# Startup and pipeline-fill rescheduling: load order, op placement in the ramp steps, and a new fourth ramp step

A Trainium2 kernel in raw Bass for eight cores, reviewed for correctness before it was run.

## The reference

~~~python
import numpy as np
import jax
import jax.numpy as jnp
def _softmax(x, axis=-1):
    return jax.nn.softmax(x, axis=axis)
def _gelu(x):
    return jax.nn.gelu(x, approximate=True)
def _silu(x):
    return jax.nn.silu(x)
def _sigmoid(x):
    return jax.nn.sigmoid(x)
def _layernorm(x, axis=-1, eps=1e-5):
    m = jnp.mean(x, axis=axis, keepdims=True)
    v = jnp.var(x, axis=axis, keepdims=True)
    return (x - m) / jnp.sqrt(v + eps)
def _scatter_add(tgt, idx, src, axis=0):
    return tgt.at[idx].add(src)
def _segment_sum(src, seg, n):
    return jax.ops.segment_sum(src, seg, n)
kernel_name = 'mk_prb_d1_jaxref_1024_024d36'
def setup_inputs(seed: int = 0):
    np.random.seed(seed)
    _w = jnp.asarray
    def _L0_attn_setup():
        import jax, jax.numpy as jnp
        import numpy as np
        B, S, D = (8, 4096, 1024)
        H, DK, DV, L = (8, 64, 64, 256)
        key = jax.random.key(seed)
        ks = jax.random.split(key, 6)
        x = jax.random.normal(ks[0], (B, S, D), dtype=jnp.float32)
        sd = 1.0 / np.sqrt(D)
        Wq = jax.random.normal(ks[1], (D, H * DK), dtype=jnp.float32) * sd
        Wk = jax.random.normal(ks[2], (D, H * DK), dtype=jnp.float32) * sd
        Wv = jax.random.normal(ks[3], (D, H * DV), dtype=jnp.float32) * sd
        betas = jax.random.normal(ks[4], (1, H, 1, DV), dtype=jnp.float32)
        Wo = jax.random.normal(ks[5], (H * DV, D), dtype=jnp.float32) * (1.0 / np.sqrt(H * DV))
        return {'x': x, 'Wq': Wq, 'Wk': Wk, 'Wv': Wv, 'betas': betas, 'Wo': Wo}
    _L0_attn_in = _L0_attn_setup()
    def _L0_ffn_setup():
        import jax, jax.numpy as jnp
        import numpy as np
        INPUT_SIZE = 1024
        OUTPUT_SIZE = 1024
        key = jax.random.key(seed)
        kx, kt, kp, ktn, kpn = jax.random.split(key, 5)
        x = jax.random.normal(kx, (8, 2048, INPUT_SIZE), dtype=jnp.float32)
        theta = jax.random.normal(kt, (INPUT_SIZE, OUTPUT_SIZE), dtype=jnp.float32) * 0.02
        phi = jax.random.normal(kp, (INPUT_SIZE, OUTPUT_SIZE), dtype=jnp.float32) * 0.02
        theta_noise = jax.random.normal(ktn, (INPUT_SIZE, OUTPUT_SIZE), dtype=jnp.float32) * 0.01
        phi_noise = jax.random.normal(kpn, (INPUT_SIZE, OUTPUT_SIZE), dtype=jnp.float32) * 0.01
        return {'x': x, 'theta': theta, 'phi': phi, 'theta_noise': theta_noise, 'phi_noise': phi_noise}
    _L0_ffn_in = _L0_ffn_setup()
    _d = {
        "L0_attn_x": _L0_attn_in["x"],
        "L0_attn_Wq": _L0_attn_in["Wq"],
        "L0_attn_Wk": _L0_attn_in["Wk"],
        "L0_attn_Wv": _L0_attn_in["Wv"],
        "L0_attn_betas": _L0_attn_in["betas"],
        "L0_attn_Wo": _L0_attn_in["Wo"],
        "L0_ffn_theta": _L0_ffn_in["theta"],
        "L0_ffn_phi": _L0_ffn_in["phi"],
        "L0_ffn_theta_noise": _L0_ffn_in["theta_noise"],
        "L0_ffn_phi_noise": _L0_ffn_in["phi_noise"],
    }
    _x0 = _d["L0_attn_x"]
    _d["L0_attn_x"] = jax.random.normal(jax.random.fold_in(jax.random.key(seed), 1), (8, 4096, 1024), dtype=_x0.dtype)
    del _x0
    return _d
def reference(L0_attn_x, L0_attn_Wq, L0_attn_Wk, L0_attn_Wv, L0_attn_betas, L0_attn_Wo, L0_ffn_theta, L0_ffn_phi, L0_ffn_theta_noise, L0_ffn_phi_noise):
    def _L0_attn_ref(x, Wq, Wk, Wv, betas, Wo):
        import jax, jax.numpy as jnp
        import numpy as np
        B, S, D = (8, 4096, 1024)
        H, DK, DV, L = (8, 64, 64, 256)
        b, s, d = x.shape
        n_seq = s // L
        xs = x.reshape(b, n_seq, L, d)
        def proj(W, dh):
            p = xs @ W
            return p.reshape(b, n_seq, L, H, dh).transpose(1, 0, 3, 2, 4)
        q = proj(Wq, DK)
        k = proj(Wk, DK)
        v = proj(Wv, DV)
        scale = 1.0 / np.sqrt(DK)
        gate = jax.nn.sigmoid(betas)
        mem0 = jnp.zeros((b, H, DK, DV), dtype=x.dtype)
        z0 = jnp.ones((b, H, DK, 1), dtype=x.dtype) / DK
        def step(carry, inp):
            mem, z = carry
            q_s, k_s, v_s = inp
            sq = jax.nn.elu(q_s) + 1.0
            att_mem = sq @ mem / (sq @ z)
            sk = jax.nn.elu(k_s) + 1.0
            mem = mem + jnp.einsum('bhlk,bhlv->bhkv', sk, v_s)
            z = z + sk.sum(axis=-2, keepdims=True).transpose(0, 1, 3, 2)
            att_dot = jax.nn.softmax(jnp.einsum('bhik,bhjk->bhij', q_s, k_s) * scale, axis=-1)
            att = att_dot @ v_s
            att = gate * att_mem + (1.0 - gate) * att
            return ((mem, z), att)
        _, outs = jax.lax.scan(step, (mem0, z0), (q, k, v))
        out = outs.transpose(1, 0, 3, 2, 4).reshape(b, s, H * DV)
        return out @ Wo
    def _L0_ffn_ref(x, theta, phi, theta_noise, phi_noise):
        import jax, jax.numpy as jnp
        import numpy as np
        INPUT_SIZE = 1024
        OUTPUT_SIZE = 1024
        real = jnp.einsum('bti,io->bto', x, jnp.cos(theta + theta_noise))
        imag = jnp.einsum('bti,io->bto', x, jnp.sin(phi + phi_noise))
        return jnp.sqrt(real * real + imag * imag)
    x = L0_attn_x
    xn = _layernorm(x, axis=-1)
    x = x + _L0_attn_ref(xn, L0_attn_Wq, L0_attn_Wk, L0_attn_Wv, L0_attn_betas, L0_attn_Wo) + _L0_ffn_ref(xn, L0_ffn_theta, L0_ffn_phi, L0_ffn_theta_noise, L0_ffn_phi_noise)
    return x
~~~

## The kernel before

This version passed the check below.

~~~python
import contextlib
import numpy as np
import ml_dtypes
import concourse.bass as bass
import concourse.mybir as mybir
from concourse.bass_utils import run_bass_kernel_spmd
F32 = mybir.dt.float32
BF16 = mybir.dt.bfloat16
AF = mybir.ActivationFunctionType
ALU = mybir.AluOpType
AX = mybir.AxisListType
NCORE = 8
S, D = 4096, 1024
NSEG = 16
NKT = D // 128
LAG = 2
NXT = LAG + 3
NAT = LAG + 2
PI_2 = float(np.pi / 2)
EPS = 1e-5
class Queue:
    def __init__(self, sem):
        self.sem = sem
        self.count = 0
        self.passed = {}
        self.items = []
    def after(self, *tokens):
        for t in tokens:
            if t is None:
                continue
            sem, value = t
            if self.passed.get(id(sem), 0) < value:
                self.passed[id(sem)] = value
                self.items.append((True, sem, value))
    def put(self, make, sig=False):
        self.items.append((False, make, (self.sem, 1) if sig else None))
        if sig:
            self.count += 1
            return (self.sem, self.count)
        return None
    def dma(self, make, slot):
        slot[1] += 16
        self.items.append((False, make, (slot[0], 16)))
        return (slot[0], slot[1])
    def run(self, eng):
        for is_wait, a, b in self.items:
            if is_wait:
                eng.wait_ge(a, b)
            else:
                li = a(eng)
                if b is not None:
                    li.then_inc(b[0], b[1])
def ci(h):
    return 4 * (h // 4) + 2 * (h % 2) + (h % 4) // 2
def build_nc():
    nc = bass.Bass("TRN2", target_bir_lowering=False)
    x_d = nc.dram_tensor("x", [S, D], F32, kind="ExternalInput").ap()
    wq_d = nc.dram_tensor("wq", [D, 512], F32, kind="ExternalInput").ap()
    wk_d = nc.dram_tensor("wk", [D, 512], F32, kind="ExternalInput").ap()
    wv_d = nc.dram_tensor("wv", [D, 512], F32, kind="ExternalInput").ap()
    wo_d = nc.dram_tensor("wo", [512, D], F32, kind="ExternalInput").ap()
    bet_d = nc.dram_tensor("betas", [1, 512], F32, kind="ExternalInput").ap()
    th_d = nc.dram_tensor("th", [D, D], F32, kind="ExternalInput").ap()
    thn_d = nc.dram_tensor("thn", [D, D], F32, kind="ExternalInput").ap()
    ph_d = nc.dram_tensor("ph", [D, D], F32, kind="ExternalInput").ap()
    phn_d = nc.dram_tensor("phn", [D, D], F32, kind="ExternalInput").ap()
    y_d = nc.dram_tensor("y", [S, D], F32, kind="ExternalOutput").ap()
    bf = ml_dtypes.bfloat16
    id_d = nc.inline_tensor(np.eye(128, dtype=bf), "identd").ap()
    sel = np.zeros((16, 8, 256), dtype=bf)
    for h in range(8):
        sel[ci(h), h, :] = 1
        sel[8 + ci(h), h, :] = 1
    sel_d = nc.inline_tensor(sel.reshape(16, 2048), "seld").ap()
    zin = np.zeros((1, 4, 65), dtype=bf)
    zin[:, :, 64] = 1.0 / 64.0
    zin_d = nc.inline_tensor(zin.reshape(1, 260), "zind").ap()
    es = contextlib.ExitStack()
    sbt = lambda name, shape, dt: es.enter_context(nc.sbuf_tensor(name, shape, dt))
    pst = lambda name, shape, dt=F32: es.enter_context(nc.psum_tensor(name, shape, dt))
    sem = lambda name: es.enter_context(nc.semaphore(name))
    wq_b = sbt("wq_b", [128, 4096], BF16)
    wk_b = sbt("wk_b", [128, 4096], BF16)
    wv_b = sbt("wv_b", [128, 4096], BF16)
    wo_b = sbt("wo_b", [128, 4096], BF16)
    cos_b = sbt("cos_b", [128, 8192], BF16)
    sin_b = sbt("sin_b", [128, 8192], BF16)
    x_sb = [sbt(f"x_sb{i}", [128, 2048], F32) for i in range(2)]
    xr_sb = [sbt(f"xr_sb{i}", [128, 2048], F32) for i in range(2)]
    stg = [sbt(f"stg{i}", [128, 2048], F32) for i in range(2)]
    xn = sbt("xn", [128, 2048], BF16)
    xnT = [sbt(f"xnT{i}", [128, 2048], BF16) for i in range(NXT)]
    aT = [sbt(f"aT{i}", [128, 1024], BF16) for i in range(NAT)]
    qT = [sbt(f"qT{i}", [128, 1024], BF16) for i in range(2)]
    kT = [sbt(f"kT{i}", [128, 1024], BF16) for i in range(2)]
    qA = sbt("qA", [128, 2048], BF16)
    kA = sbt("kA", [128, 2048], BF16)
    eq = sbt("eq", [128, 1024], BF16)
    ek = sbt("ek", [128, 1024], BF16)
    rq = sbt("rq", [128, 1024], BF16)
    rk = sbt("rk", [128, 1024], BF16)
    sqT = sbt("sqT", [128, 1024], BF16)
    skT = sbt("skT", [128, 1024], BF16)
    skn = sbt("skn", [128, 1024], BF16)
    v1 = sbt("v1", [128, 1056], BF16)
    vg = sbt("vg", [128, 1056], BF16)
    PT = sbt("PT", [128, 4096], BF16)
    t1 = [sbt(f"t1_{u}", [128, 512], BF16) for u in range(2)]
    t2 = sbt("t2", [128, 512], BF16)
    att = [sbt(f"att{u}", [128, 512], BF16) for u in range(2)]
    ffv = stg[1][:, :].bitcast(BF16)
    rr = [sbt(f"rr{u}", [128, 1024], BF16)[:, :] for u in range(2)]
    ii = [ffv[:, 2048 + 1024 * u:3072 + 1024 * u] for u in range(2)]
    ss = sbt("ss", [128, 1024], BF16)
    lns = sbt("lns", [128, 1024], F32)
    mz = sbt("mz", [128, 260], BF16)
    gt = sbt("gt", [128, 260], F32)
    omg = sbt("omg", [128, 512], BF16)
    m_sb = sbt("m_sb", [128, 256], BF16)
    nm = sbt("nm", [128, 16], F32)
    mhl = sbt("mhl", [128, 160], BF16)
    rz = sbt("rz", [128, 8], F32)
    rd = sbt("rd", [128, 8], F32)
    st6 = sbt("st6", [128, 24], F32)
    mv = sbt("mv", [128, 4], F32)
    rstd = sbt("rstd", [128, 2], F32)
    lnv = sbt("lnv", [128, 2], F32)
    nmr = sbt("nmr", [128, 2], F32)
    ident = sbt("ident", [128, 128], BF16)
    ones_r = sbt("ones_r", [1, 128], BF16)
    zinit = sbt("zinit", [1, 260], BF16)
    cb = sbt("cb", [128, 4], F32)
    Dp = [pst(f"pd{i}", [128, 1024]) for i in range(2)]
    M0 = pst("pm0", [128, 1024])
    M1 = pst("pm1", [128, 1024], BF16)
    MEM = pst("pmem", [128, 260])
    pe, dve, act, pool, sp = (Queue(sem(n)) for n in ("s_pe", "s_dve", "s_act", "s_pool", "s_sp"))
    slot = lambda name: [sem(name), 0]
    d_x = [[slot(f"d_x{i}{u}") for u in range(2)] for i in range(2)]
    d_xr = [slot(f"d_xr{i}") for i in range(2)]
    d_y = [[slot(f"d_y{i}{u}") for u in range(2)] for i in range(2)]
    d_q = [slot("d_q0"), slot("d_q1")]
    d_k = [slot("d_k0"), slot("d_k1")]
    d_m = slot("d_m")
    d_c = [slot(f"d_c{i}") for i in range(4)]
    d_w = [slot(f"d_w{i}") for i in range(2)]
    d_h = [slot(f"d_h{i}") for i in range(6)]
    d_f = [slot(f"d_f{i}") for i in range(6)]
    d_a = [slot(f"d_a{i}") for i in range(6)]
    T = {}
    dfree = [None, None]
    m0free = [None]
    m1free = [None]
    dn = [0]
    def dunit():
        k = dn[0] % 2
        dn[0] += 1
        return k
    T["ident"] = sp.dma(lambda e: e.dma_start(ident[:, :], id_d[:, :]), d_c[0])
    def load_x(t):
        if not 0 <= t < NSEG:
            return
        for u in range(2):
            sp.after(T.get(("xn", t - 2, 1)))
            T["x", t, u] = sp.dma(
                lambda e, u=u: e.dma_start(x_sb[t % 2][:, 1024 * u:1024 * u + 1024],
                                           x_d[256 * t + 128 * u:256 * t + 128 * u + 128, :]),
                d_x[t % 2][u])
    cos_stage = cos_b[:, :].bitcast(F32)
    sin_stage = sin_b[:, :].bitcast(F32)
    wstage = (xr_sb[0][:, :], xr_sb[1][:, :], cos_stage[:, 0:2048], cos_stage[:, 2048:4096],
              sin_stage[:, 0:2048], sin_stage[:, 2048:4096])
    def load_w(n):
        w_d = (wq_d, wk_d, wv_d)[n // 2][512 * (n % 2):512 * (n % 2) + 512, :]
        T["w", n] = sp.dma(lambda e: e.dma_start(
            wstage[n].rearrange("p (k m) -> p k m", k=4), w_d.rearrange("(k p) m -> p k m", p=128)), d_h[n])
    def wcast(n, q):
        dst = (wq_b, wk_b, wv_b)[n // 2][:, 2048 * (n % 2):2048 * (n % 2) + 2048]
        q.after(T["w", n])
        if q is act:
            T["wb", n] = act.put(lambda e: e.activation(dst, wstage[n], AF.Identity), sig=True)
        else:
            T["wb", n] = dve.put(lambda e: e.tensor_copy(dst, wstage[n]), sig=True)
    T["zin"] = sp.dma(lambda e: e.dma_start(zinit[:, :], zin_d[:, :]), d_c[3])
    load_x(0)
    T["betas"] = sp.dma(lambda e: e.dma_start(lns[:, 0:512], bet_d[0:1, :].broadcast_to([128, 512])), d_c[1])
    for n in range(4):
        load_w(n)
    load_x(1)
    for n in (4, 5):
        load_w(n)
    T["sel"] = sp.dma(lambda e: e.dma_start(kA[64:80, :], sel_d[:, :]), d_c[2])
    def load_wo():
        T["wo_b"] = pool.dma(lambda e: e.dma_start(
            wo_b[:, :].rearrange("p (k m) -> p k m", k=4), wo_d[:, :].rearrange("(k p) m -> p k m", p=128)), d_w[0])
    pool.put(lambda e: e.memset(cb[:, 0:1], PI_2))
    pool.put(lambda e: e.memset(cb[:, 1:2], EPS))
    T["cb"] = pool.put(lambda e: e.memset(cb[:, 2:3], 1e-19), sig=True)
    pool.put(lambda e: e.memset(ones_r[:, :], 1.0))
    pool.put(lambda e: e.memset(mhl[:, :], 0.0))
    pool.put(lambda e: e.memset(gt[:, :], 1.0))
    pool.put(lambda e: e.memset(v1[:, :], 1.0))
    T["pool0"] = pool.put(lambda e: e.memset(vg[:, :], 1.0), sig=True)
    act.after(T["cb"])
    act.put(lambda e: e.activation(cb[:, 3:4], cb[:, 1:2], AF.Ln))
    def gates():
        act.after(T["betas"])
        a = act.put(lambda e: e.activation(lns[:, 0:512], lns[:, 0:512], AF.Exp, scale=-1.0), sig=True)
        dve.after(a)
        b = dve.put(lambda e: e.tensor_scalar_add(lns[:, 0:512], lns[:, 0:512], 1.0), sig=True)
        dve.after(b)
        c = dve.put(lambda e: e.reciprocal(lns[:, 512:1024], lns[:, 0:512]), sig=True)
        dve.after(c, T["pool0"])
        dve.put(lambda e: e.tensor_scalar(omg[:, :], lns[:, 512:1024], -1.0, 1.0, ALU.mult, ALU.add))
        g4 = lns[:, 512:1024].rearrange("p (j r c) -> p j r c", r=2, c=64)
        gt3 = gt[:, :].rearrange("p (j c) -> p j c", c=65)
        dve.put(lambda e: e.tensor_copy(gt3[0:64, :, 0:64], g4[0:64, :, 0, :]))
        T["g"] = dve.put(lambda e: e.tensor_copy(gt3[64:128, :, 0:64], g4[64:128, :, 1, :]), sig=True)
        pe.after(T["zin"], T["pool0"])
        z = pe.put(lambda e: e.matmul(MEM[:, :], ones_r[:, :], zinit[:, :], start=True, stop=False,
                                      skip_group_check=True), sig=True)
        dve.after(z, T["g"])
        T["mz", 0] = dve.put(lambda e: e.tensor_tensor(mz[:, :], MEM[:, :], gt[:, :], ALU.mult), sig=True)
    fsrc = []
    for a_d, n_d, w_s in ((th_d, thn_d, cos_b), (ph_d, phn_d, sin_b)):
        for p in range(4):
            fsrc.append((a_d[256 * p:256 * p + 256, :].rearrange("(g p) d -> p g d", p=128),
                         n_d[256 * p:256 * p + 256, :].rearrange("(g p) d -> p g d", p=128),
                         w_s[:, 2048 * p:2048 * p + 2048]))
    fbuf = (stg[0][:, :], stg[1][:, :], sin_stage[:, 0:2048], sin_stage[:, 2048:4096],
            xr_sb[0][:, :], xr_sb[1][:, :], stg[0][:, :], stg[1][:, :])
    fslot = (0, 1, 2, 3, 4, 5, 0, 1)
    def fload(n):
        if n == 0:
            pool.after(T["w", 4])
        elif n in (2, 3):
            pool.after(T["wb", n + 2])
        elif n in (4, 5):
            pool.after(T["wb", n - 4])
        elif n in (6, 7):
            pool.after(T["fw", n - 6])
        T["f", n] = pool.dma(
            lambda e: e.dma_start(fbuf[n].rearrange("p (g d) -> p g d", g=2), fsrc[n][0]), d_f[fslot[n]])
    def fnoise(n):
        pool.after(T["f", n])
        T["fa", n] = pool.dma(
            lambda e: e.dma_start(fbuf[n].rearrange("p (g d) -> p g d", g=2), fsrc[n][1], accum_op=ALU.add),
            d_a[fslot[n]])
    def fsine(n):
        act.after(T["fa", n], T["cb"])
        if n >= 4:
            act.after(T["fw", 3])
        bias = {"bias": cb[:, 0:1]} if n < 4 else {}
        T["fw", n] = act.put(lambda e: e.activation(fsrc[n][2], fbuf[n], AF.Sin, **bias), sig=True)
    def ln_stats(c, u):
        xs = x_sb[c % 2]
        dve.after(T["x", c, u])
        for k in range(2):
            o = 1024 * u + 512 * k
            T["bn", c, u] = dve.put(
                lambda e, o=o, k=k: e.bn_stats(st6[:, 12 * u + 6 * k:12 * u + 6 * k + 6], xs[:, o:o + 512]),
                sig=(k == 1))
    def ln_scale(c, us=(0, 1)):
        lo, hi = us[0], us[-1] + 1
        dve.after(T["bn", c, us[-1]], T.get(("lnc", c - 1)))
        for u in us:
            t = dve.put(lambda e, u=u: e.bn_aggr(mv[:, 2 * u:2 * u + 2], st6[:, 12 * u:12 * u + 12]), sig=(u == us[-1]))
        mv3 = mv[:, :].rearrange("p (u c) -> p u c", c=2)[:, lo:hi, :]
        act.after(t, T["pool0"])
        t = act.put(lambda e: e.activation(lnv[:, lo:hi].unsqueeze(2), mv3[:, :, 1:2], AF.Ln, bias=cb[:, 1:2]), sig=True)
        act.after(t, T.get(("xn", c - 1, 1)))
        T["rstd", c] = act.put(lambda e: e.activation(rstd[:, lo:hi], lnv[:, lo:hi], AF.Exp, scale=-0.5), sig=True)
    def ln_shift(c, us=(0, 1)):
        lo, hi = us[0], us[-1] + 1
        mv3 = mv[:, :].rearrange("p (u c) -> p u c", c=2)[:, lo:hi, :]
        dve.after(T["rstd", c])
        T["lnc", c] = dve.put(lambda e: e.scalar_tensor_tensor(
            nmr[:, lo:hi].unsqueeze(2), mv3[:, :, 0:1], -1.0, rstd[:, lo:hi].unsqueeze(2), ALU.mult, ALU.mult), sig=True)
    def ln_affine(c, u):
        xs = x_sb[c % 2]
        dve.after(T["lnc", c], T.get(("xt", c - 1, u)))
        T["xn", c, u] = dve.put(lambda e: e.tensor_scalar(
            xn[:, 1024 * u:1024 * u + 1024], xs[:, 1024 * u:1024 * u + 1024],
            rstd[:, u:u + 1], nmr[:, u:u + 1], ALU.mult, ALU.add), sig=True)
    def transp(c, u):
        pe.after(T["xn", c, u], T["ident"], m1free[0])
        for dt in range(NKT):
            t = pe.put(lambda e, dt=dt: e.transpose(M1[:, 128 * dt:128 * dt + 128],
                                                    xn[:, 1024 * u + 128 * dt:1024 * u + 128 * dt + 128],
                                                    ident[:, :]), sig=(dt == NKT - 1))
        T["xt", c, u] = t
        dst = xnT[c % NXT][:, :].rearrange("p (k n) -> p k n", k=NKT)[:, :, 128 * u:128 * u + 128]
        dve.after(t, T.get(("ffd", c - NXT)))
        T["xnT", c, u] = dve.put(lambda e: e.tensor_copy(dst, M1[:, :].rearrange("p (k n) -> p k n", k=NKT)),
                                 sig=True)
        m1free[0] = T["xnT", c, u]
    def proj(b, w_b, k, mt):
        xt = xnT[b % NXT]
        for kt in range(NKT):
            t = pe.put(lambda e, kt=kt: e.matmul(
                Dp[k][:, 256 * mt:256 * mt + 256],
                w_b[:, 512 * kt + 128 * mt:512 * kt + 128 * mt + 128],
                xt[:, 256 * kt:256 * kt + 256],
                start=(kt == 0), stop=(kt == NKT - 1)), sig=(mt == 3 and kt == NKT - 1))
        return t
    def half_copies(src, dst, dslots, token, free):
        d4 = dst[0:64, :].rearrange("p (j r c) -> p j r c", r=2, c=256)
        out = []
        for r in range(2):
            s3 = src[64 * r:64 * r + 64, :].rearrange("p (j c) -> p j c", c=256)
            sp.after(token, free)
            out.append(sp.dma(lambda e, r=r, s3=s3: e.dma_start(d4[:, :, r, :], s3), dslots[r]))
        return out
    def q_mm(b, mt):
        if mt == 0:
            T["kq"] = dunit()
            pe.after(T["xnT", b, 0], T["xnT", b, 1], T["wb", 0], T["wb", 1], dfree[T["kq"]])
        k = T["kq"]
        t = proj(b, wq_b, k, mt)
        if mt == 3:
            act.after(t, T.get(("S", b - 2)), *T.get(("qA", b - 2), ()))
            T["qT", b] = act.put(lambda e: e.activation(qT[b % 2][:, :], Dp[k][:, :], AF.Identity), sig=True)
            act.after(T.get(("sq", b - 1)))
            T["eq", b] = dfree[k] = act.put(lambda e: e.activation(eq[:, :], Dp[k][:, :], AF.Exp), sig=True)
    def q_elu(b):
        dve.after(T["qT", b])
        r = dve.put(lambda e: e.tensor_scalar(rq[:, :], qT[b % 2][:, :], 0.0, 1.0, ALU.max, ALU.add), sig=True)
        dve.after(r, T["eq", b], T.get(("A", b - 1)))
        T["sq", b] = dve.put(lambda e: e.tensor_tensor(sqT[:, :], eq[:, :], rq[:, :], ALU.min), sig=True)
    def k_mm(b, mt):
        if mt == 0:
            T["kk"] = dunit()
            pe.after(T["wb", 2], T["wb", 3], dfree[T["kk"]])
        k = T["kk"]
        t = proj(b, wk_b, k, mt)
        if mt == 3:
            act.after(t, *T.get(("kA", b - 2), ()))
            T["kT", b] = act.put(lambda e: e.activation(kT[b % 2][:, :], Dp[k][:, :], AF.Identity), sig=True)
            act.after(T.get(("sk", b - 1)))
            T["ek", b] = dfree[k] = act.put(lambda e: e.activation(ek[:, :], Dp[k][:, :], AF.Exp), sig=True)
    def copies(b):
        T["qA", b] = half_copies(qT[b % 2], qA, d_q, T["qT", b], T.get(("ST", b - 1)))
        T["kA", b] = half_copies(kT[b % 2], kA, d_k, T["kT", b], T.get(("ST", b - 1)))
    def k_elu(b):
        dve.after(T["kT", b])
        r = dve.put(lambda e: e.tensor_scalar(rk[:, :], kT[b % 2][:, :], 0.0, 1.0, ALU.max, ALU.add), sig=True)
        dve.after(r, T["ek", b], T.get(("skt", b - 1)))
        T["sk", b] = dve.put(lambda e: e.tensor_tensor(skT[:, :], ek[:, :], rk[:, :], ALU.min), sig=True)
    def sk_natural(b):
        pe.after(T["sk", b], m1free[0])
        for u in range(2):
            for j in range(4):
                t = pe.put(lambda e, u=u, j=j: e.transpose(
                    M1[:, 512 * u + 128 * j:512 * u + 128 * j + 128],
                    skT[:, 256 * j + 128 * u:256 * j + 128 * u + 128], ident[:, :]), sig=(u == 1 and j == 3))
        T["skt", b] = t
        act.after(t, T.get(("mem", b - 1)))
        T["skn", b] = act.put(lambda e: e.activation(skn[:, :], M1[:, :], AF.Identity), sig=True)
        m1free[0] = T["skn", b]
    v1_4 = v1[:, :].rearrange("p (u h c) -> p u h c", u=2, c=66)
    vg_4 = vg[:, :].rearrange("p (u h c) -> p u h c", u=2, c=66)
    def v_mm(b, n):
        u, kh = n // 2, n % 2
        if n == 0:
            T["kv"] = dunit()
            pe.after(T["wb", 4], T["wb", 5], dfree[T["kv"]])
        k = T["kv"]
        xt = xnT[b % NXT]
        for kt in range(4 * kh, 4 * kh + 4):
            t = pe.put(lambda e, kt=kt: e.matmul(
                Dp[k][:, 512 * u:512 * u + 512], xt[:, 256 * kt + 128 * u:256 * kt + 128 * u + 128],
                wv_b[:, 512 * kt:512 * kt + 512], start=(kt == 0), stop=(kt == NKT - 1)),
                sig=(u == 1 and kt == NKT - 1))
        if n == 3:
            act.after(t, T["pool0"], T.get(("mem", b - 1)), T.get(("vg", b - 1)))
            T["v1", b] = dfree[k] = act.put(lambda e: e.activation(
                v1_4[:, :, :, 0:64], Dp[k][:, :].rearrange("p (u h c) -> p u h c", u=2, c=64), AF.Identity), sig=True)
    def v_gate(b):
        dve.after(T["v1", b], T["g"], T.get(("AV", b - 1)))
        om = omg[:, :].rearrange("p (h c) -> p h c", c=64)
        for u in range(2):
            T["vg", b] = dve.put(lambda e, u=u: e.tensor_tensor(
                vg_4[:, u, :, 0:64], v1_4[:, u, :, 0:64], om, ALU.mult), sig=(u == 1))
    def scores(a, j):
        u, p = j // 2, j % 2
        pe.after(T["qT", a], T["kT", a], m0free[0])
        for n in range(4):
            h = 4 * p + n
            bank, sl, r, jj = h % 2, (h % 4) // 2, 64 * (h % 2), h // 2
            t = pe.put(lambda e, bank=bank, sl=sl, r=r, jj=jj: e.matmul(
                M0[:, 512 * bank + 256 * sl:512 * bank + 256 * sl + 256],
                qT[a % 2][r:r + 64, 256 * jj + 128 * u:256 * jj + 128 * u + 128],
                kT[a % 2][r:r + 64, 256 * jj:256 * jj + 256], start=True, stop=True), sig=(n == 3))
        T["S", a] = t
        dve.after(t)
        o = 8 * u + 4 * p
        T["nm", a] = m0free[0] = dve.put(lambda e: e.reduce_max(
            nm[:, o:o + 4], M0[:, :].rearrange("p (g c) -> p g c", c=256), axis=AX.X, negate=True), sig=True)
    def shift_split(a):
        hl = mhl[:, :].rearrange("p (u c) -> p u c", u=2)[:, :, 64:80]
        nm3 = nm[:, :].rearrange("p (u c) -> p u c", u=2)
        dve.after(T["nm", a], T.get(("mT", a - 1)), T["pool0"])
        t = dve.put(lambda e: e.tensor_copy(hl[:, :, 0:8], nm3), sig=True)
        dve.after(t)
        T["mhl", a] = dve.put(lambda e: e.tensor_tensor(hl[:, :, 8:16], nm3, hl[:, :, 0:8], ALU.subtract), sig=True)
    def shift_rows(a):
        pe.after(T["mhl", a], m1free[0])
        for u in range(2):
            t = pe.put(lambda e, u=u: e.transpose(M1[0:80, 128 * u:128 * u + 128], mhl[:, 80 * u:80 * u + 80],
                                                  ident[:, :]), sig=(u == 1))
        T["mT", a] = t
        rows = qA[64:80, :].rearrange("p (h c) -> p h c", h=8)
        if a <= LAG:
            act.after(t, T.get(("ST", a - 1)))
            T["m", a] = m1free[0] = act.put(lambda e: e.activation(
                rows, M1[64:80, 0:256].unsqueeze(1).broadcast_to([16, 8, 256]), AF.Identity), sig=True)
            return
        dve.after(t, T.get(("m", a - 1)))
        T["msb", a] = m1free[0] = dve.put(lambda e: e.tensor_copy(m_sb[64:80, :], M1[64:80, 0:256]), sig=True)
        sp.after(T["msb", a], T.get(("ST", a - 1)))
        T["m", a] = sp.dma(lambda e: e.dma_start(rows, m_sb[64:80, :].unsqueeze(1).broadcast_to([16, 8, 256])), d_m)
    rz3 = rz[:, :].rearrange("p (r j) -> p r j", r=2)
    rd3 = rd[:, :].rearrange("p (r j) -> p r j", r=2)
    m0v = M0[:, :].rearrange("p (r x) -> p r x", r=2)[:, :, 0:260].rearrange("p r (j c) -> p r j c", c=65)
    def by_head(t):
        return t[:, :].rearrange("p (j r c) -> p r j c", r=2, c=64)
    def mem_read(a, u):
        pe.after(T["sq", a], T["mz", a], m0free[0])
        for h in range(8):
            r, jj = h % 2, h // 2
            t = pe.put(lambda e, r=r, jj=jj: e.matmul(
                M0[:, 512 * r + 65 * jj:512 * r + 65 * jj + 65],
                sqT[64 * r:64 * r + 64, 256 * jj + 128 * u:256 * jj + 128 * u + 128],
                mz[64 * r:64 * r + 64, 65 * jj:65 * jj + 65], start=True, stop=True), sig=(h == 7))
        T["A", a] = t
        dve.after(t)
        z = dve.put(lambda e: e.reciprocal(rz3.unsqueeze(3), m0v[:, :, :, 64:65]), sig=True)
        dve.after(z)
        T["t1", a, u] = m0free[0] = dve.put(lambda e: e.tensor_tensor(
            by_head(t1[u]), m0v[:, :, :, 0:64], rz3.unsqueeze(3).broadcast_to([128, 2, 4, 64]), ALU.mult), sig=True)
    def mem_update(a):
        if a == NSEG - 1:
            return
        pe.after(T["skn", a], T["v1", a], T["mz", a])
        for u in range(2):
            for h in range(8):
                r, jj = h % 2, h // 2
                t = pe.put(lambda e, u=u, h=h, r=r, jj=jj: e.matmul(
                    MEM[64 * r:64 * r + 64, 65 * jj:65 * jj + 65],
                    skn[:, 512 * u + 64 * h:512 * u + 64 * h + 64],
                    v1_4[:, u, h, 0:65], start=False,
                    stop=(a == NSEG - 2 and u == 1 and h >= 6), skip_group_check=True), sig=(u == 1 and h == 7))
        T["mem", a] = t
        dve.after(t)
        T["mz", a + 1] = dve.put(lambda e: e.tensor_tensor(mz[:, :], MEM[:, :], gt[:, :], ALU.mult), sig=True)
    def scores_t(a, q):
        pe.after(T["m", a], *T["qA", a], *T["kA", a], T["sel"], m0free[0])
        for hh in range(2):
            h = 2 * q + hh
            for kt in range(2):
                t = pe.put(lambda e, hh=hh, h=h, kt=kt: e.matmul(
                    M0[:, 512 * hh + 256 * kt:512 * hh + 256 * kt + 256],
                    kA[0:80, 256 * h + 128 * kt:256 * h + 128 * kt + 128],
                    qA[0:80, 256 * h:256 * h + 256], start=True, stop=True), sig=(hh == 1 and kt == 1))
        T["ST", a] = t
        act.after(t, T.get(("AV", a - 1)))
        T["PT", a] = m0free[0] = act.put(lambda e: e.activation(
            PT[:, 1024 * q:1024 * q + 1024], M0[:, :], AF.Exp, scale=0.125), sig=True)
    def attend(a, u):
        pe.after(T["PT", a], T["vg", a], m0free[0])
        for h in range(8):
            r, jj = h % 2, h // 2
            for kt in range(2):
                t = pe.put(lambda e, h=h, r=r, jj=jj, kt=kt: e.matmul(
                    M0[:, 512 * r + 65 * jj:512 * r + 65 * jj + 65],
                    PT[:, 512 * h + 256 * kt + 128 * u:512 * h + 256 * kt + 128 * u + 128],
                    vg_4[:, kt, h, 0:65], start=(kt == 0), stop=(kt == 1)), sig=(h == 7 and kt == 1))
        T["AV", a] = t
        dve.after(t)
        z = dve.put(lambda e: e.reciprocal(rd3.unsqueeze(3), m0v[:, :, :, 64:65]), sig=True)
        dve.after(z)
        z = m0free[0] = dve.put(lambda e: e.tensor_tensor(
            by_head(t2), m0v[:, :, :, 0:64], rd3.unsqueeze(3).broadcast_to([128, 2, 4, 64]), ALU.mult), sig=True)
        dve.after(z, T["t1", a, u], T.get(("attt", a - 1, u)))
        T["att", a, u] = dve.put(lambda e: e.tensor_tensor(att[u][:, :], t1[u][:, :], t2[:, :], ALU.add), sig=True)
    def att_turn(a, u):
        pe.after(T["att", a, u], m1free[0])
        for ft in range(4):
            t = pe.put(lambda e, ft=ft: e.transpose(M1[:, 128 * ft:128 * ft + 128],
                                                    att[u][:, 128 * ft:128 * ft + 128], ident[:, :]), sig=(ft == 3))
        T["attt", a, u] = t
        dst = aT[a % NAT][:, :].rearrange("p (k n) -> p k n", k=4)[:, :, 128 * u:128 * u + 128]
        dve.after(t, T.get(("wo", a - NAT)))
        T["aT", a, u] = m1free[0] = dve.put(lambda e: e.tensor_copy(
            dst, M1[:, 0:512].rearrange("p (k n) -> p k n", k=4)), sig=True)
    def load_xr(f):
        if not 0 <= f < NSEG:
            return
        sp.after(T.get(("y", f - 2, 0)), T.get(("y", f - 2, 1)), T["fw", 4 + f % 2])
        T["xr", f] = sp.dma(lambda e: e.dma_start(
            xr_sb[f % 2][:, :].rearrange("p (u d) -> p u d", u=2),
            x_d[256 * f:256 * f + 256, :].rearrange("(u p) d -> p u d", u=2)), d_xr[f % 2])
    def wo_mm(f, n):
        u, half = n // 2, n % 2
        if half == 0:
            T["kw"] = dunit()
            pe.after(T["aT", f, u], T["wo_b"], dfree[T["kw"]])
        k = T["kw"]
        for ft in range(4):
            t = pe.put(lambda e, ft=ft: e.matmul(
                Dp[k][:, 512 * half:512 * half + 512],
                aT[f % NAT][:, 256 * ft + 128 * u:256 * ft + 128 * u + 128],
                wo_b[:, 1024 * ft + 512 * half:1024 * ft + 512 * half + 512],
                start=(ft == 0), stop=(ft == 3)), sig=(half == 1 and ft == 3))
        if half == 1:
            T["wo", f] = t
            xs = xr_sb[f % 2][:, 1024 * u:1024 * u + 1024]
            dve.after(t, T["xr", f])
            T["r1", f, u] = dfree[k] = dve.put(lambda e: e.tensor_tensor(xs, Dp[k][:, :], xs, ALU.add), sig=True)
    def ff_mm(f, u, w, n):
        half, kh = n // 2, n % 2
        w_b, dst, nm_ = ((cos_b, rr[u], "rr"), (sin_b, ii[u], "ii"))[w]
        if n == 0:
            T["kf"] = dunit()
            pe.after(*(T["fw", 4 * w + p] for p in range(4)), dfree[T["kf"]])
        k = T["kf"]
        xt = xnT[f % NXT]
        for kt in range(4 * kh, 4 * kh + 4):
            t = pe.put(lambda e, kt=kt: e.matmul(
                Dp[k][:, 512 * half:512 * half + 512], xt[:, 256 * kt + 128 * u:256 * kt + 128 * u + 128],
                w_b[:, 1024 * kt + 512 * half:1024 * kt + 512 * half + 512],
                start=(kt == 0), stop=(kt == NKT - 1)), sig=(half == 1 and kt == NKT - 1))
        if n == 3:
            T["ffd", f] = t
            act.after(t, T.get(("ss", f - 1, u)), T["fw", 7] if w else None)
            T[nm_, f, u] = dfree[k] = act.put(lambda e: e.activation(dst, Dp[k][:, :], AF.Square), sig=True)
    def magnitude(f, u):
        xs = xr_sb[f % 2][:, 1024 * u:1024 * u + 1024]
        dve.after(T["rr", f, u], T["ii", f, u], T.get(("ln_last",)))
        T["ss", f, u] = dve.put(lambda e: e.tensor_tensor(ss[:, :], rr[u], ii[u], ALU.add), sig=True)
        act.after(T["ss", f, u], T["pool0"], T.get(("fin_last",)))
        T["ln", f, u] = act.put(lambda e: e.activation(lns[:, :], ss[:, :], AF.Ln, bias=cb[:, 2:3]), sig=True)
        T["ln_last",] = T["ln", f, u]
        act.after(T["ln", f, u])
        T["mg", f, u] = act.put(lambda e: e.activation(lns[:, :], lns[:, :], AF.Exp, scale=0.5), sig=True)
    def finish(f, u):
        xs = xr_sb[f % 2][:, 1024 * u:1024 * u + 1024]
        dve.after(T["mg", f, u], T["r1", f, u])
        T["fin", f, u] = dve.put(lambda e: e.tensor_tensor(xs, xs, lns[:, :], ALU.add), sig=True)
        T[("fin_last",)] = T["fin", f, u]
        sp.after(T["fin", f, u])
        T["y", f, u] = sp.dma(lambda e: e.dma_start(
            y_d[256 * f + 128 * u:256 * f + 128 * u + 128, :], xs), d_y[f % 2][u])
    def on(t, fn, *args):
        if 0 <= t < NSEG:
            fn(t, *args)
    def fstream(part):
        if part == 0:
            for n in range(6):
                fload(n)
                if n > 0:
                    fnoise(n - 1)
            fnoise(5)
            load_wo()
        else:
            fload(6)
            fload(7)
            fnoise(6)
            fnoise(7)
    ops = {"sh": ("a", shift_split), "sr": ("a", shift_rows), "mu": ("a", mem_update), "elq": ("b", q_elu),
           "elk": ("b", k_elu), "cp": ("b", copies), "n": ("b", sk_natural), "vg": ("b", v_gate),
           "n-": ("a", sk_natural), "vg-": ("a", v_gate), "lnsc": ("c", ln_scale), "lnsh": ("c", ln_shift), "ldx": ("c2", load_x), "ldr": ("f1", load_xr),
           "ldr0": ("f", load_xr)}
    for n in range(4):
        ops[f"s{n}"] = ("a", scores, n)
        ops[f"p{n}"] = ("a", scores_t, n)
        ops[f"q{n}"] = ("b", q_mm, n)
        ops[f"k{n}"] = ("b", k_mm, n)
        ops[f"v{n}"] = ("b", v_mm, n)
        ops[f"v{n}-"] = ("a", v_mm, n)
        for tag, shift in (("f", ""), ("f1", "'")):
            ops[f"w{n}" + shift] = (tag, wo_mm, n)
            ops[f"c{n}" + shift] = (tag, ff_mm, 0, 0, n)
            ops[f"d{n}" + shift] = (tag, ff_mm, 0, 1, n)
            ops[f"e{n}" + shift] = (tag, ff_mm, 1, 0, n)
            ops[f"g{n}" + shift] = (tag, ff_mm, 1, 1, n)
    for u in range(2):
        ops[f"a{u}"] = ("a", mem_read, u)
        ops[f"av{u}"] = ("a", attend, u)
        ops[f"x{u}"] = ("a", att_turn, u)
        ops[f"x{u}-"] = ("a0", att_turn, u)
        ops[f"st{u}"] = ("c", ln_stats, u)
        ops[f"af{u}"] = ("c", ln_affine, u)
        ops[f"t{u}"] = ("c", transp, u)
        for tag, shift in (("f0", "-"), ("f", ""), ("f1", "'")):
            ops[f"mg{u}" + shift] = (tag, magnitude, u)
            ops[f"fin{u}" + shift] = (tag, finish, u)
    def step(i, order):
        seg = {"a0": i - 1, "a": i, "b": i + 1, "c": i + 2, "c2": i + 4,
               "f0": i - LAG - 1, "f": i - LAG, "f1": i - LAG + 1}
        for name in order.split():
            if name[0] == "F":
                for m in range(2 * int(name[1]), 2 * int(name[1]) + 2):
                    fsine(m)
                continue
            if name[0] == "L":
                fstream(int(name[1]))
                continue
            if name[0] == "W":
                wcast(int(name[1]), act if name[2] == "a" else dve)
                continue
            tag, fn, *args = ops[name]
            if 0 <= seg[tag] < NSEG and not (name == "ldr" and i < LAG):
                fn(seg[tag], *args)
    full = """s0 q0 x1- q1 q2 s1 st0 q3 mg1- k0 k1 s2 fin1- k2 k3 c0 s3 sh c1 c2 c3 sr ldr a0 v0 v1 a1 st1 v2 mu
        lnsc elq v3 w0 elk w1 p0 d0 lnsh af0 d1 p1 af1 ldx d2 d3 t0 p2 w2 w3 t1 p3 cp e0 e1 av0 e2 e3 av1 n mg0
        g0 vg g1 x0 g2 fin0 g3"""
    enter = "q0 q1 q2 q3 st0 st1 lnsc k0 k1 k2 k3 lnsh af0 af1 ldx elq elk t0 t1 cp"
    first = """s0 n- q0 q1 W4a s1 st0 q2 q3 W5d L0 s2 st1 k0 k1 s3 sh lnsc k2 k3 a0 sr v0- v1- a1 v2- v3- mu vg- p0 lnsh
        af0 v0 elq p1 af1 ldx v1 elk p2 t0 v2 p3 v3 cp t1 av0 n av1 F0 L1 vg x0"""
    second = """s0 q0 x1- q1 s1 st0 q2 q3 s2 st1 k0 k1 s3 sh lnsc k2 k3 a0 sr v0 a1 v1 mu lnsh af0 p0 elq v2 p1 af1 ldx
        elk v3 p2 t0 p3 cp t1 av0 n av1 F1 vg x0"""
    third = """s0 q0 x1- q1 q2 s1 st0 q3 k0 k1 s2 k2 k3 F2 c0 s3 sh c1 c2 c3 sr ldr0 a0 v0 v1 a1 st1 v2 mu
        lnsc elq v3 e0 elk e1 p0 e2 lnsh af0 e3 p1 af1 ldx w0 w1 t0 p2 w2 w3 t1 p3 cp ldr av0 av1 n F3 d0 d1
        d2 vg d3 x0 mg0 g0 g1 fin0 g2 g3"""
    last = """s0 c0 x1- c1 c2 s1 mg1- c3 d0 d1 s2 fin1- d2 d3 w0 s3 sh mg0 w1 e0 e1 sr ldr a0 e2 e3 fin0 a1
        g0 g1 g2 g3 p0 w2 w3 mg1 p1 c0' c1' p2 fin1 c2' c3' p3 d0' d1' av0 d2' d3' av1 w0' w1' x0 mg0'
        e0' e1' x1 fin0' e2' e3' g0' g1' g2' g3' w2' w3'"""
    final = "mg1- ldr0 w0 w1 fin1- c0 c1 c2 c3 d0 d1 d2 d3 w2 w3 mg0 e0 e1 e2 e3 fin0 g0 g1 g2 g3 mg1 fin1"
    for u in range(2):
        ln_stats(0, u)
        ln_scale(0, (u,))
        ln_shift(0, (u,))
        ln_affine(0, u)
        transp(0, u)
    wcast(0, act)
    wcast(1, dve)
    gates()
    wcast(2, act)
    wcast(3, act)
    load_x(2)
    step(-1, enter)
    step(0, first)
    step(1, second)
    step(2, third)
    for i in range(3, NSEG - 1):
        step(i, full)
    step(NSEG - 1, last)
    step(NSEG + LAG - 1, final)
    for k in range(2):
        for u in range(2):
            sp.after((d_y[k][u][0], d_y[k][u][1]))
    blk = es.enter_context(nc.Block())
    with es:
        @blk.sync
        def _(e):
            sp.run(e)
        @blk.gpsimd
        def _(e):
            pool.run(e)
        @blk.scalar
        def _(e):
            act.run(e)
        @blk.tensor
        def _(e):
            pe.run(e)
        @blk.vector
        def _(e):
            dve.run(e)
    return nc
def kernel(L0_attn_x, L0_attn_Wq, L0_attn_Wk, L0_attn_Wv, L0_attn_betas,
           L0_attn_Wo, L0_ffn_theta, L0_ffn_phi, L0_ffn_theta_noise,
           L0_ffn_phi_noise):
    x = np.asarray(L0_attn_x)
    nc = build_nc()
    common = {
        "wq": np.ascontiguousarray(L0_attn_Wq),
        "wk": np.ascontiguousarray(L0_attn_Wk),
        "wv": np.ascontiguousarray(L0_attn_Wv),
        "wo": np.ascontiguousarray(L0_attn_Wo),
        "betas": np.ascontiguousarray(np.asarray(L0_attn_betas).reshape(1, 512)),
        "th": np.ascontiguousarray(L0_ffn_theta),
        "thn": np.ascontiguousarray(L0_ffn_theta_noise),
        "ph": np.ascontiguousarray(L0_ffn_phi),
        "phn": np.ascontiguousarray(L0_ffn_phi_noise),
    }
    in_maps = [dict(common, x=np.ascontiguousarray(x[b])) for b in range(NCORE)]
    res = run_bass_kernel_spmd(nc, in_maps, core_ids=list(range(NCORE)))
    out = np.stack([np.asarray(res.results[b]["y"]) for b in range(NCORE)],
                   axis=0)
    return out
~~~

## The change

The change shortens the pipeline ramp of the fused attention and FFN kernel without touching any op's arithmetic. The first three weight slabs are loaded ahead of the betas. The segment-1 transposes and the segment-0 ELU work leave the `enter` step so that segment-0 scores can start sooner. FFN sine-branch work for segment 0 moves out of `third` into a new `fourth` step, where it overlaps attention for segment 3, and every `ldx` now follows `cp` on the sync queue so that the q/k half copies are not held behind x loads.

~~~diff
--- before.py
+++ after.py
@@ -182,11 +182,12 @@
         else:
             T["wb", n] = dve.put(lambda e: e.tensor_copy(dst, wstage[n]), sig=True)
     T["zin"] = sp.dma(lambda e: e.dma_start(zinit[:, :], zin_d[:, :]), d_c[3])
     load_x(0)
+    for n in range(3):
+        load_w(n)
     T["betas"] = sp.dma(lambda e: e.dma_start(lns[:, 0:512], bet_d[0:1, :].broadcast_to([128, 512])), d_c[1])
-    for n in range(4):
-        load_w(n)
+    load_w(3)
     load_x(1)
     for n in (4, 5):
         load_w(n)
     T["sel"] = sp.dma(lambda e: e.dma_start(kA[64:80, :], sel_d[:, :]), d_c[2])
@@ -566,9 +567,9 @@
             fload(6)
             fload(7)
             fnoise(6)
             fnoise(7)
-    ops = {"sh": ("a", shift_split), "sr": ("a", shift_rows), "mu": ("a", mem_update), "elq": ("b", q_elu),
+    ops = {"sh": ("a", shift_split), "sr": ("a", shift_rows), "mu": ("a", mem_update), "elq": ("b", q_elu), "elq-": ("a", q_elu), "elk-": ("a", k_elu),
            "elk": ("b", k_elu), "cp": ("b", copies), "n": ("b", sk_natural), "vg": ("b", v_gate),
            "n-": ("a", sk_natural), "vg-": ("a", v_gate), "lnsc": ("c", ln_scale), "lnsh": ("c", ln_shift), "ldx": ("c2", load_x), "ldr": ("f1", load_xr),
            "ldr0": ("f", load_xr)}
     for n in range(4):
@@ -577,9 +578,9 @@
         ops[f"q{n}"] = ("b", q_mm, n)
         ops[f"k{n}"] = ("b", k_mm, n)
         ops[f"v{n}"] = ("b", v_mm, n)
         ops[f"v{n}-"] = ("a", v_mm, n)
-        for tag, shift in (("f", ""), ("f1", "'")):
+        for tag, shift in (("f0", "-"), ("f", ""), ("f1", "'")):
             ops[f"w{n}" + shift] = (tag, wo_mm, n)
             ops[f"c{n}" + shift] = (tag, ff_mm, 0, 0, n)
             ops[f"d{n}" + shift] = (tag, ff_mm, 0, 1, n)
             ops[f"e{n}" + shift] = (tag, ff_mm, 1, 0, n)
@@ -591,8 +592,9 @@
         ops[f"x{u}-"] = ("a0", att_turn, u)
         ops[f"st{u}"] = ("c", ln_stats, u)
         ops[f"af{u}"] = ("c", ln_affine, u)
         ops[f"t{u}"] = ("c", transp, u)
+        ops[f"t{u}-"] = ("b", transp, u)
         for tag, shift in (("f0", "-"), ("f", ""), ("f1", "'")):
             ops[f"mg{u}" + shift] = (tag, magnitude, u)
             ops[f"fin{u}" + shift] = (tag, finish, u)
     def step(i, order):
@@ -612,18 +614,20 @@
             tag, fn, *args = ops[name]
             if 0 <= seg[tag] < NSEG and not (name == "ldr" and i < LAG):
                 fn(seg[tag], *args)
     full = """s0 q0 x1- q1 q2 s1 st0 q3 mg1- k0 k1 s2 fin1- k2 k3 c0 s3 sh c1 c2 c3 sr ldr a0 v0 v1 a1 st1 v2 mu
-        lnsc elq v3 w0 elk w1 p0 d0 lnsh af0 d1 p1 af1 ldx d2 d3 t0 p2 w2 w3 t1 p3 cp e0 e1 av0 e2 e3 av1 n mg0
+        lnsc elq v3 w0 elk w1 p0 d0 lnsh af0 d1 p1 af1 d2 d3 t0 p2 w2 w3 t1 p3 cp ldx e0 e1 av0 e2 e3 av1 n mg0
         g0 vg g1 x0 g2 fin0 g3"""
-    enter = "q0 q1 q2 q3 st0 st1 lnsc k0 k1 k2 k3 lnsh af0 af1 ldx elq elk t0 t1 cp"
-    first = """s0 n- q0 q1 W4a s1 st0 q2 q3 W5d L0 s2 st1 k0 k1 s3 sh lnsc k2 k3 a0 sr v0- v1- a1 v2- v3- mu vg- p0 lnsh
-        af0 v0 elq p1 af1 ldx v1 elk p2 t0 v2 p3 v3 cp t1 av0 n av1 F0 L1 vg x0"""
-    second = """s0 q0 x1- q1 s1 st0 q2 q3 s2 st1 k0 k1 s3 sh lnsc k2 k3 a0 sr v0 a1 v1 mu lnsh af0 p0 elq v2 p1 af1 ldx
-        elk v3 p2 t0 p3 cp t1 av0 n av1 F1 vg x0"""
+    enter = "q0 q1 q2 q3 st0 st1 lnsc k0 k1 k2 k3 lnsh af0 af1 cp ldx"
+    first = """s0 t0- t1- elk- q0 n- q1 W4a s1 elq- st0 q2 q3 W5d L0 s2 st1 k0 k1 s3 sh lnsc k2 k3 a0 sr v0- v1- a1
+        v2- v3- mu vg- p0 lnsh af0 v0 elq p1 af1 v1 elk p2 t0 v2 p3 v3 cp ldx av0 t1 n av1 F0 L1 vg x0"""
+    second = """s0 q0 x1- q1 s1 st0 q2 q3 s2 st1 k0 k1 s3 sh lnsc k2 k3 a0 sr v0 a1 v1 mu lnsh af0 p0 elq v2 p1 af1
+        elk v3 p2 t0 p3 cp ldx t1 av0 n av1 F1 vg x0"""
     third = """s0 q0 x1- q1 q2 s1 st0 q3 k0 k1 s2 k2 k3 F2 c0 s3 sh c1 c2 c3 sr ldr0 a0 v0 v1 a1 st1 v2 mu
-        lnsc elq v3 e0 elk e1 p0 e2 lnsh af0 e3 p1 af1 ldx w0 w1 t0 p2 w2 w3 t1 p3 cp ldr av0 av1 n F3 d0 d1
-        d2 vg d3 x0 mg0 g0 g1 fin0 g2 g3"""
+        lnsc elq v3 e0 elk e1 p0 e2 lnsh af0 e3 p1 af1 w0 w1 t0 p2 w2 w3 t1 p3 cp ldx ldr av0 av1 n F3 vg x0"""
+    fourth = """s0 q0 x1- q1 q2 s1 st0 q3 d0- d1- s2 d2- d3- k0 s3 sh k1 k2 k3 mg0- sr a0 g0- g1- a1 fin0- g2- g3-
+        mu st1 lnsc elq v0 v1 v2 v3 mg1- p0 elk c0 c1 fin1- ldr lnsh af0 p1 c2 c3 af1 t0 w0 w1 p2 d0 d1 d2 d3 t1
+        p3 cp ldx e0 e1 av0 mg0 e2 e3 av1 n w2 w3 g0 vg g1 x0 g2 fin0 g3"""
     last = """s0 c0 x1- c1 c2 s1 mg1- c3 d0 d1 s2 fin1- d2 d3 w0 s3 sh mg0 w1 e0 e1 sr ldr a0 e2 e3 fin0 a1
         g0 g1 g2 g3 p0 w2 w3 mg1 p1 c0' c1' p2 fin1 c2' c3' p3 d0' d1' av0 d2' d3' av1 w0' w1' x0 mg0'
         e0' e1' x1 fin0' e2' e3' g0' g1' g2' g3' w2' w3'"""
     final = "mg1- ldr0 w0 w1 fin1- c0 c1 c2 c3 d0 d1 d2 d3 w2 w3 mg0 e0 e1 e2 e3 fin0 g0 g1 g2 g3 mg1 fin1"
@@ -642,9 +646,10 @@
     step(-1, enter)
     step(0, first)
     step(1, second)
     step(2, third)
-    for i in range(3, NSEG - 1):
+    step(3, fourth)
+    for i in range(4, NSEG - 1):
         step(i, full)
     step(NSEG - 1, last)
     step(NSEG + LAG - 1, final)
     for k in range(2):
~~~

## The check

The check is the build for the chip, then a run in the instruction-level simulator with its race detector on. The run must end, and the outputs must be finite and agree with the reference within bounds. The ways it can end:

A. it passes
B. a data race: two accesses to the same memory (SBUF, PSUM or DRAM) that nothing orders, a PSUM bank conflict among them
C. a semaphore race: a wait that different increments can meet, or an increment or clear that is not ordered with a wait and can change what the wait sees
D. deadlock or hang: instructions wait on each other for ever, whether the build finds the cycle, the simulator stops, or the run times out
E. NaN or inf turns up in an output or on the way
F. wrong values: finite, but they differ from the reference by more than the check allows
G. a read of memory that was never written or still holds another tile's data, or an access out of bounds
H. the build refuses the kernel: no space, an operand or instruction that the hardware rules do not allow, or a check of the builder such as low-precision accumulation
I. the chip stops the program with an error

## The review, before the run

The emitters are almost untouched, so the risk lies in the order strings. A token obtained through `T.get` that is not yet set drops its wait silently. A token set several times per segment is too early if it is read before its last setting.

**Deadlock.** Every wait names a token already created when the string was walked, and each engine runs its items in that order. The walk is therefore a topological order, so no cycle is possible. A missing direct `T[...]` key would be a Python error. `n-` needs `T["sk",0]`, and `elk-` precedes it. `q0` in `first` needs `xnT` of segment 1, and `t0- t1-` precede it.

**Step 0.**
- `eq` is rewritten by `q3` after `T.get(("sq", 0))`, and `elq-` comes before `q3`.
- `ek` is rewritten by `k3` after `sk` 0, which `elk-` sets.
- The later `elq` (segment 1) needs `A` 0 complete, and `a0` and `a1` both precede it. The later `elk` needs `skt` 0 from `n-`.
- `xn` is single-buffered. `af0`/`af1` for segment 2 wait on `("xt", 1, u)`, set by `t0-`/`t1-`.
- `M1` passes through `m1free` along t0-, t1-, n-, sr in traced order.
- `qT[0]` is rewritten in step 1 while DVE's `rq` had read it. ACT already waited on `sq` 0 before `eq` 1, so this is ordered.

**Dp units.** `dunit()` alternates two PSUM pairs, so each unit must close before the second opening after it. In `fourth` the units run strictly in sequence: q, d-, k, g-, v, c, w0-1, d, e, w2-3, g. None is left open, and `T["kf"]` and `T["kw"]` are never shared by two open units.

**Step 3 has f0=0, f=1, f1=2, a=3, b=4, c=5. This deserves the least trust.**
- `xnT`: `transp(5)` writes `xnT[0]` (5 % 5), still read by the deferred `d-` and `g-` of segment 0. The copy waits on `("ffd", 0)`. `g3-` precedes `t0`, so the token is the last reader's.
- `rr`/`ii`: segment 1's `c3` and `d3` need `ss` (0,0) from `mg0-`. `e3` and `g3` need `ss` (0,1) from `mg1-`. All are set earlier.
- `lns`/`ss`: the order is mg0- fin0- mg1- fin1- mg0 fin0, so `ln_last` and `fin_last` protect the single buffers.
- `xr_sb[0]`: `ldr` loads segment 2 after `y` (0,0) and (0,1). `fin0-` and `fin1-` both precede it.
- `ii` lies in `stg[1]`, and its writes wait on `T["fw", 7]`. `F3` is still in `third`, before `d0-`.
- `mu` follows `a1`, so `mz` is not overwritten under `mem_read`. `v3` follows `mu`, which protects `v1`.
- `p3` precedes `cp`, so `copies` sees the last `ST`. `av1` precedes `vg`.
- `aT`: `wo` of segment 0 finishes in `third`, before `aT[0]` is reused in step 4.

**Coverage.** `third` plus `fourth` cover segment 0: c, e, w there and d, g, both magnitudes and both finishes here. For segment 1, `fourth` has every op of `full` and leaves only `mg1`/`fin1` for step 4's `mg1-`/`fin1-`. The loop now starts at 4, so no step is skipped or repeated. `last` and `final` see the same state as before.

**DMA semaphores.** `ldx` follows `af1` everywhere, so `("xn", t-2, 1)` exists. Its slot is idle by then, because the previous load was consumed. Successive q/k copies are separated by `ST`, which waited on the earlier pair. The `xr` and `y` slots are separated by finish and load waits. Betas and weights have their own slots.

**Build and numerics.** There are no new tiles, shapes, dtypes or semaphores. The new names do not meet the `F`, `L` or `W` prefixes. Dropping `ldx` behind `cp` only delays x loads that are used two steps later. The arithmetic per op is identical.

Every suspicion closes on an existing wait or on same-engine order.

A 94%, B 3%, C 0.5%, D 0.5%, E 0.3%, F 0.8%, G 0.5%, H 0.3%, I 0.1%.

Forecast: A.

## The result

The version passed the check. It also gave the right result on a Trainium2 chip.

## An earlier try

An earlier version of this change failed with a data race:

~~~text
RaceCondition: Single-core race (core 0)
READ(eq) without proper synchronization with prior op WRITE(eq) which is Activation instruction #19, but this READ is only synchronized with Activation instructions through #15.
Prior Instruction I-428 : ACT Activation out=[dt.bfloat16@eq_set:[[1024, 128], [1, 1024]]] in=[dt.float32@pd0_set:[[1024, 128], [1, 1024]], 0, 1, 0] func=ActivationFunctionType.Exp  update:S[s_act]++1
Current Instruction I-6285 : DVE TensorTensor out=[dt.bfloat16@sqT_set:[[1024, 128], [1, 1024]]] in=[dt.bfloat16@eq_set:[[1024, 128], [1, 1024]], dt.bfloat16@rq_set:[[1024, 128], [1, 1024]]] op=AluOpType.min  update:S[s_dve]++1
~~~

From that version to this one:

~~~diff
--- before.py
+++ after.py
@@ -618,7 +618,7 @@
         lnsc elq v3 w0 elk w1 p0 d0 lnsh af0 d1 p1 af1 d2 d3 t0 p2 w2 w3 t1 p3 cp ldx e0 e1 av0 e2 e3 av1 n mg0
         g0 vg g1 x0 g2 fin0 g3"""
     enter = "q0 q1 q2 q3 st0 st1 lnsc k0 k1 k2 k3 lnsh af0 af1 cp ldx"
-    first = """s0 t0- t1- elk- q0 n- q1 W4a s1 st0 q2 q3 elq- W5d L0 s2 st1 k0 k1 s3 sh lnsc k2 k3 a0 sr v0- v1- a1
+    first = """s0 t0- t1- elk- q0 n- q1 W4a s1 elq- st0 q2 q3 W5d L0 s2 st1 k0 k1 s3 sh lnsc k2 k3 a0 sr v0- v1- a1
         v2- v3- mu vg- p0 lnsh af0 v0 elq p1 af1 v1 elk p2 t0 v2 p3 v3 cp ldx av0 t1 n av1 F0 L1 vg x0"""
     second = """s0 q0 x1- q1 s1 st0 q2 q3 s2 st1 k0 k1 s3 sh lnsc k2 k3 a0 sr v0 a1 v1 mu lnsh af0 p0 elq v2 p1 af1
         elk v3 p2 t0 p3 cp ldx t1 av0 n av1 F1 vg x0"""
~~~

## Which parts matter

Each of these was run through the same check:

- the change without its part at lines 186 to 188 (from `T["betas"] = sp.dma(lambda e: e.dma_start(lns[:, 0:512], bet_d[0:1, :]`) of the kernel before: passed the check

## Why

No emitter changed. Orderings still come from tokens passed to `after`, so the question is whether each token exists, and is the last one, when its wait is emitted. `after` drops a missing one without complaint: `if t is None: continue`.

**`eq` in step 0, the place the earlier try decides.** `eq` is one buffer. At `mt == 3`, `q_mm` emits `act.after(T.get(("sq", b - 1)))` and then the Exp into `eq`. In `first`, `q3` handles b = 1, so the token it needs is `("sq", 0)`, which only `elq-` sets.

The earlier try had `s1 st0 q2 q3 elq- W5d`. The lookup gave None, and ACT could overwrite `eq` before DVE had read segment 0's values.

The tool's numbers fit a count of ACT instructions:
- The warm-up Ln is 1, and the segment-0 layernorm is 2 to 5.
- `wcast(0, act)` is 6, the gates Exp is 7, and slabs 2 and 3 are 8 and 9.
- In `enter`, qT 0 is 10, eq 0 is 11, the layernorm pair is 12 and 13, kT 0 is 14 and ek 0 is 15.
- In `first`, skn 0 is 16, `W4a` is 17, qT 1 is 18 and eq 1 is 19.

DVE was synchronized through #15 because `elk-` had waited for ek 0. The unordered write, #19, is segment 1's Exp. The wait on `T["eq", 0]`, #11, was already covered and could not help.

This version has `s1 elq- st0 q2 q3`, so the token exists. Moving that one name separates the failing run from the passing one.

The try built because `mem_read` looks up `T["sq", a]` directly, and `elq-` still stood before `a0`. While the strings are walked, only a direct lookup turns a late producer into an error.

**Its neighbours in step 0.**
- `ek` has the same pattern: `k3` looks up `T.get(("sk", b - 1))`, and `elk-` precedes it. Placing `elk-` after `n-` would raise a KeyError, since `sk_natural` uses `T["sk", b]`.
- `xn` is overwritten by `af0` and `af1` for segment 2 after `t0- t1-` have been emitted.
- `M1` is handed through `m1free[0]` in the order t0-, t1-, n-, sr.

**`xnT[0]` in step 3.** Segment 0's `d-` and `g-` now run in `fourth`, and `t0` and `t1` there rewrite `xnT[0]` for segment 5 (5 % 5 = 0). `transp` asks for `dve.after(t, T.get(("ffd", c - NXT)))`. Both tokens are on the PE semaphore and `t` is the larger, so `after` emits only `t`.

What protects the buffer is that `d3-` stands before `t0` and `g3-` before `t1` in the string: PE's signal for `t` comes after those matmuls. With `g3-` after `t1`, the copy could overwrite data that segment 0 still reads. That slip was not run.

**FFN single buffers in step 3.** `c3` and `d3` of segment 1 rewrite `rr[0]` and `ii[0]` and need `("ss", 0, 0)`, which `mg0-` sets earlier. `e3` and `g3` need `("ss", 0, 1)`, set by `mg1-`. `ss` and `lns` follow mg0-, fin0-, mg1-, fin1-, mg0, fin0 through `ln_last` and `fin_last`. `ldr` reloads `xr_sb[0]` after both y stores of segment 0, because `fin1-` stands just before it.

**`Dp`.** `dunit()` alternates two units. In `fourth` each unit closes before the next opens: q, d-, k, g-, v, c, w0 w1, d, e, w2 w3, g.

**Load order.** Betas and each weight slab have their own semaphores. The version without that part also passed, so passing the check does not depend on it.

**Not settled.** No run isolates `fourth`, the moved `ldx` or the moved `t0- t1-`. Nothing shown says whether the ramp became shorter.

## On a chip

The chip gave the right result, but nothing shown says how many runs or timings that covers. The PSUM page of the Trainium skill says that the hardware does not arbitrate colliding accesses to one bank and quadrant, so the semaphore order in the code must hold at every timing, not just the timings that were run.

## The review in hindsight

The forecast was right. The deciding step was "`eq` is rewritten by `q3` after `T.get(("sq", 0))`, and `elq-` comes before `q3`": this is exactly the order that the earlier try had wrong. The opening rule, that an unset token "drops its wait silently", is the mechanism of that failure.

Two points were weaker. The review said of `xnT[0]` that "The copy waits on `("ffd", 0)`". In `after`, the transpose token `t` comes first on the same PE semaphore with a larger value, so no separate `ffd` wait is emitted. The order of `d3-` before `t0` and of `g3-` before `t1` carries the safety, and the review did state that `g3-` precedes `t0`.

It also gave the least trust to step 3, while the only failure shown lay in step 0. The `T.get` in `q_mm` with a producer newly moved into the same step was the tighter spot.

## What to carry to other kernels

When a schedule is an order string and waits come from a table of tokens, check every optional lookup against the new order: a producer moved behind its consumer removes the wait without an error while the kernel is built. For a single buffer, find the instruction that overwrites it next and check both that the last reader of the old contents is emitted before it and that the overwriting engine waits, directly or through other waits, for that reader to finish. A reader that waits only for its own writer is not safe if a later writer may already have run, as the race on `eq` showed.
